# A change to a kernel

A Trainium2 kernel in raw Bass. Each change is traced through the code before it is run; then its result is given, and at the end why.

## The inputs

From the reference program:

~~~python
kernel_name = 'mk_sandwich_d1_jaxref_r8_b0f2b5'
~~~

The reference program's inputs, by name, type and shape:

~~~text
L0_attn_x: float32 [8, 256, 256]
L0_attn_Wq: float32 [256, 256]
L0_attn_Wk: float32 [256, 64]
L0_attn_Wv: float32 [256, 64]
L0_attn_Wo: float32 [256, 256]
L0_attn_b_out: float32 [256]
L0_ffn_w_router: float32 [8, 256]
L0_ffn_wg: float32 [8, 640, 256]
L0_ffn_wu: float32 [8, 640, 256]
L0_ffn_wd: float32 [8, 256, 640]
L0_ffn_sg: float32 [2, 640, 256]
L0_ffn_su: float32 [2, 640, 256]
L0_ffn_sd: float32 [2, 256, 640]
~~~

## The kernel

This version passes the check below. Parts that the changes do not touch are left out, as marked.

~~~python
from contextlib import ExitStack
import concourse.bass as bass
from concourse import mybir
F32 = mybir.dt.float32
F32R = mybir.dt.float32r
BF16 = mybir.dt.bfloat16
U32 = mybir.dt.uint32
ALU = mybir.AluOpType
ACT = mybir.ActivationFunctionType
AXX = mybir.AxisListType.X
P = 128
NB = 8
NT = 16
NG = 8
NE = 8
IC = 5
TG = 4
SUB = (2 * NT * P + NE * (P - 1)) // P
WIDE = (SUB - NE + 1) // 2
SLIM = SUB - 2 * WIDE
UNITS = [u for _, u in sorted([((2 * k + 1) / (2 * WIDE), (2 * k, 2)) for k in range(WIDE)] +
                              [((2 * j + 1) / (2 * SLIM), (2 * WIDE + j, 1)) for j in range(SLIM)])]
NK = len(UNITS)
DENSE = TG * IC
CHUNKS = [(0, c % IC, 1) for c in range(DENSE)]
for k in range(NK):
    CHUNKS += [(k + 1, m, 1) for m in range(IC)] if UNITS[k][1] == 2 else [(k + 1, 0, 2), (k + 1, 2, 2), (k + 1, 4, 1)]
LAST = len(CHUNKS)
CHUNKS += [(NK + 1, c % IC, 1) for c in range(DENSE)]
NC = len(CHUNKS)
AHEAD = 20000
PIECES = ((0, 2), (2, 4), (4, 5))
EPS = 1e-5
LEAD = 7
START = -24
LAGS = (8, 12)
LAG = 16
EARLY = 55
SOON = 16
SHARED = 8
WARM = {"mean": (12,), "f_qkv": (0, 0, 0, 34), "early": (14, 5, 4, 3, 3, 3, 3), "late": (6,)}
JOIN = 64
LAST4 = NT - 4
SCALE = 8 ** -0.5
NEVER = -1e30
FRONT = {"f_stats": -96, "f_dev": -93, "f_qkv": -78, "f_taken": -78, "f_rope": -74, "f_first": -69, "f_second": -67, "f_third":
# ... lines 47 to 51 left out
BACK = {"b_turn": 46, "b_turned": 45, "b_out": 53, "b_taken": 54, "b_dev": 55, "b_add": 57, "b_stats2": 61, "b_dev2": 63,
        "b_norm2": 66, "b_turn2": 70, "b_high": 69, "b_low": 68, "b_route": 75, "b_kept": 73}
ORDER = "x a 2 b d l s1 s0 m0 s2 w m1 v t V m2 m3 s3 T W"
PICKS = ((0, 14), (14, 2))
TAILS = (3, 2, 1, 2, 2, 3, 1, 1, 3, 3, 1, 2, 1, 3)
RANK, TOKEN, ROWS0 = 11, 17, 19.0
PICK = {3: [(0, 0)], 4: [(0, 1)], 5: [(0, 2), (0, 3), (0, 4)], 6: [(0, 5), (0, 6)], 7: [(0, 7), (0, 8)], 8: [(0, 9), (1, 0), (1,
        1)], 9: [(1, 2), (1, 3), (1, 4), (1, 5), (1, 6), (1, 7), (1, 8), (1, 9)]}
CHOOSE = {9: [0], 10: [1, 2, 3, 4, 5, 6, 7, 8], 12: [9, 10, 11, 12], 13: [13, 14], 14: [15], 15: [16, 17, 18, 19],
          17: [20, 21], 18: [22]}
def sequence(c):
    return CHUNKS[c][0]
def first_of(q):
    return [c[0] for c in CHUNKS].index(q)
def narrow(c):
    return DENSE <= c < LAST and UNITS[sequence(c) - 1][1] == 1
def wide_of(c):
    return 128 * CHUNKS[c][2] if narrow(c) else 256 if DENSE <= c < LAST else 512
def ends(c):
    return CHUNKS[c][1] + CHUNKS[c][2] == IC
def user(q, m):
    return max(c for c in range(NC) if CHUNKS[c][0] == q and CHUNKS[c][1] <= m < CHUNKS[c][1] + CHUNKS[c][2])
# ... lines 74 to 95 left out
def plan():
# ... lines 97 to 101 left out
    def sides(n):
        for b in range(NB):
            for stages, lag in (((FRONT0, FRONT1)[b] if b < 2 else FRONT, LAGS[b] if b < 2 else LAG), (BACK, 16)):
                for what, at in stages.items():
                    for T in range(2):
                        if n == max(32 * b + at + lag * T, 4 * START):
                            out.append((what, 2 * b + T))
                            if out[-1] == ("f_dev", 1):
                                out.append(("mean", 0))
# ... lines 111 to 165 left out
    for c in range(NC + 4):
# ... lines 167 to 207 left out
            m = c - LAST - 2
            out.extend(("mix", i) for i in ((2 * m - 4, 2 * m - 3) if m < 4 else (m,)))
        if c < NC + 1:
            out.extend(("finish", i) for i in done)
            done = stats[:2]
            stats = stats[2:]
            out.extend(("o_stats", i) for i in done)
        elif c == NC + 1:
            for t in range(4):
                out.append(("last", LAST4 + t))
                if t:
                    out.append(("scale", LAST4 + t - 1))
            out.extend(("finish", i) for i in (LAST4, LAST4 + 1, NT - 1, LAST4 + 2))
    return out
def banks(stages):
    use, after, lates, pair, count, ring, crossed = {}, {}, {}, {}, [0] * 8, [3, 4, 5, 6], 0
    for s in stages:
        if s[0] == "ring":
            ring = list(s[1])
        elif s[0] in ("mean", "f_qkv", "early", "late", "turn", "back", "b_turn", "b_out", "b_turn2", "b_route"):
            n = 2 if s[0] == "late" else 1
            b = min((b for b in ring if b + n - 1 in ring), key=lambda b: max(ring.index(b + m) for m in range(n)))
            wide = max(pair.get(b + m, 0) for m in range(n))
            for m in range(n):
                ring.remove(b + m)
                ring.append(b + m)
            if n == 2:
                lates[s[1]] = (b, count[b], count[b + 1], wide)
                pair[b] = pair[b + 1] = s[1] + 1
            else:
                count[b] += 1
                use[s] = (b, count[b])
                after[s] = wide
        elif s[0] == "up" and not DENSE <= s[1] < LAST:
            b = 2 * (s[1] % 2)
            for m in range(2):
                count[b + m] += 1
                use["up", s[1], m] = (b + m, count[b + m])
        elif s[0] == "up":
            b = s[1] % 4
            count[b] += 1
            use[s] = (b, count[b])
        elif s[0] in ("rank", "token", "xt", "cross"):
            b = 6 + crossed % 2
            crossed += 1
            count[b] += 1
            use[s] = (b, count[b])
        elif s[0] == "down" and CHUNKS[s[1]][1] == 0:
            for b in (4 + sequence(s[1]) % 2,) if DENSE <= s[1] < LAST else (4, 5, 6, 7) if s[1] == NC - IC else (4, 5):
                count[b] += 1
                use["down", s[1], b] = (b, count[b])
    return use, after, lates
class Waits:
    def __init__(self, eng):
        self.eng, self.known = eng, {}
    def wait_ge(self, sem, value):
        if value > self.known.get(sem, 0):
            self.eng.wait_ge(sem, value)
            self.known[sem] = value
def build(nc, x, xt, wqkv, wo, bout, wr, wsh, wa, wb, wc, rope, cf32, cbf, crf, out):
    ctx = ExitStack()
    with ctx:
        def sem(name):
            return ctx.enter_context(nc.semaphore(name))
        def sb(name, shape, dt, stack=ctx):
            return stack.enter_context(nc.sbuf_tensor(name, shape, dt))
        PS = ctx.enter_context(nc.psum_tensor("PS", [P, 4096], F32))
        def bank(b, lo=0, hi=512):
            return PS[:, 512 * b + lo:512 * b + hi]
        X1 = sb("X1", [P, NT, 256], F32)
        first = ExitStack()
        XT = sb("XT", [P, 2, NT * P], F32, first)
        first.close()
        XH = sb("XH", [P, 2, NT * P], F32R)
        XL = sb("XL", [P, 2, NT * P], F32R)
        RAW0 = sb("RAW0", [P, 3840], F32)
        BN = sb("BN", [P, 51, 6], F32)
        MV = sb("MV", [P, 51, 2], F32)
        VE = sb("VE", [P, 48], F32)
        RS = sb("RS", [P, 48], F32)
        mhalf = sb("mhalf", [P, 1], F32)
        CF = sb("CF", [P, 512], F32)
        identf = CF[:, 0:128]
        LT = CF[:, 128:192]
# ... lines 292 to 297 left out
        CR = sb("CR", [P, 256], BF16)
        ES = sb("ES", [P, NT, NE], F32)
        CMB = sb("CMB", [P, NT, NE], F32)
        WRF = sb("WRF", [P, 16], F32)
        WRX = sb("WRX", [P, 2, 2, 8], F32R)
        behind = ExitStack()
        CTX = sb("CTX", [P, 2, 2, 256], F32, behind)
        CTT = sb("CTT", [P, 2, 256], F32, behind)
        YY = sb("YY", [P, 2, 256], F32, behind)
        BO = sb("BO", [P, 256], F32, behind)
        WO = sb("WO", [P, 2, 256], F32, behind)
        BB = sb("BB", [1, 3, 256], BF16, behind)
        BR = sb("BR", [1, 2, 256], F32, behind)
        B3 = sb("B3", [P, 256], BF16, behind)
        ones3 = sb("ones3", [P, 128], BF16, behind)
        EW = sb("EW", [P, NT, 2 * NE], F32, behind)
# ... lines 314 to 317 left out
        def ab(name, shape, dt):
            return sb(name, shape, dt, att)
        QC = ab("QC", [P, 2, 32, 64], BF16)
        KC = ab("KC", [P, 2, NG, 2, 64], BF16)
        WQ = ab("WQ", [P, 2, 384], F32)
        ROPE = ab("ROPE", [P, 2, 16], F32)
        mean = ab("mean", [P, P], F32)
        RQ = ab("RQ", [P, 2, 384], F32)
        RA = ab("RA", [P, 2, 320], F32)
        RB = ab("RB", [P, 2, 320], F32)
        RR = ab("RR", [P, 2, 320], F32)
        RT = ab("RT", [P, 2, 320], F32)
        QT = ab("QT", [P, 3, 16, 256], BF16)
        KT = ab("KT", [P, 3, NG, 256], BF16)
        VZ = ab("VZ", [P, 4, 2, 4, 96], F32)
        YC = ab("YC", [P, 2, 256], F32)
        RC = ab("RC", [P, 2, 8], F32)
        NMT = ab("NMT", [48, 2, 256], BF16)
        NM = ab("NM", [P, 2, 2, 16], F32)
        NR = ab("NR", [P, 2, 16], F32)
        NBF = ab("NBF", [P, 2, 48], BF16)
        PF = ab("PF", [P, 3, 1536], F32)
        CB = ab("CB", [P, 166], BF16)
# ... lines 341 to 343 left out
        WH = [sb("WH0", [P, 3840], F32R)]
        WL = [sb("WL0", [P, 3840], F32R)]
        SS = sb("SS", [P, 2, 512], F32)
        HF = sb("HF", [P, 2, 512], F32)
        HH = sb("HH", [P, 4, 512], F32R)
        HL = sb("HL", [P, 4, 512], F32R)
        ACC = sb("ACC", [P, NT, 256], F32)
        early = ExitStack()
        RK = sb("RK", [P, 3, 1024], F32, early)
        E46 = sb("E46", [P, 2 * NT, SUB], BF16, early)
        OHV = sb("OHV", [P, 2 * NT, 2, SUB], BF16, early)
        ALO = sb("ALO", [P, 2 * NT, P], BF16, early)
        early.close()
        late = ExitStack()
        YG = sb("YG", [P, NT - 1, 2, 256], F32, late)
        late.close()
        RAW = [RAW0, RAW1]
        WH.append(sb("WH1", [P, 3840], F32R))
        WL.append(sb("WL1", [P, 3840], F32R))
        SG = sb("SG", [P, 3, 128], F32)
        SM = sb("SM", [P, 2, 16], F32)
        SELB = sb("SELB", [P, NT, NE], BF16)
        CNT = sb("CNT", [P, 8], F32)
        C64 = sb("C64", [P, 2, 8, 8], F32)
        NBK = sb("NBK", [P, 2, 8], F32)
        BASE = sb("BASE", [P, 2, 8], F32)
        CUM = sb("CUM", [P, 2, 8], F32)
        FST = sb("FST", [P, 2], F32)
        BACK1 = sb("BACK1", [P, 3, 8], F32)
        SL = sb("SL", [P, NT, NE], F32)
        EQ = sb("EQ", [P, NT, NE], F32)
        SAB = sb("SAB", [P, 2, NT], F32)
        SUMS = sb("SUMS", [P, NT], F32)
        WAB = sb("WAB", [P, 2, NT], F32)
        SIDX = sb("SIDX", [P, 2 * NT], U32)
        LOU = sb("LOU", [P, 2, 2 * NT], U32)
        LOF = sb("LOF", [P, 2, 2 * NT], F32)
        IDS = sb("IDS", [P, 2 * SUB], F32)
        XIDX = sb("XIDX", [P, SUB], U32)
        GE = sb("GE", [P, 2, NK, NE], F32)
        EB = sb("EB", [P, 2, NK], F32)
        WIDX = sb("WIDX", [P, NK], U32)
        XG = sb("XG", [P, 2, 2, 256], F32)
        XGH = sb("XGH", [P, 2, 512], F32R)
        XGL = sb("XGL", [P, 2, 512], F32R)
        YO = sb("YO", [P, 2, 2, 256], F32)
        XN2 = nc.dram_tensor("xn2", (NT * P, 256), F32, kind="Internal").ap()
        YS = nc.dram_tensor("ys", (SUB * P, 256), F32, kind="Internal").ap()
        full = [sem(f"full{b}") for b in range(8)]
        free = [sem(f"free{b}") for b in range(8)]
        d_x = [sem(f"d_x{b}") for b in range(NB)]
        d_q, d_k = ([sem(f"d_{n}{T}") for T in range(2)] for n in "qk")
        d_nm = [sem(f"d_nm{a}") for a in range(2)]
        d_cf, d_wq, d_rp, d_cb, d_wo, d_bo, d_wr, d_cr, d_out = (
            sem(n) for n in ("d_cf", "d_wq", "d_rp", "d_cb", "d_wo", "d_bo", "d_wr", "d_cr", "d_out"))
        d_raw = [[sem(f"d_raw{r}{k}") for k in range(3)] for r in range(2)]
        d_sh = [sem(f"d_sh{k}") for k in range(3)]
        d_xn, d_xg, d_ys = ([sem(f"{n}{k}") for k in range(2)] for n in ("d_xn", "d_xg", "d_ys"))
        d_yg = [sem(f"d_yg{i}") for i in range(NT)]
        picked = [sem(f"picked{k}") for k in range(2)]
        dn4, l_acc, o_z = sem("dn4"), sem("l_acc"), sem("o_z")
        l_nb, l_n = sem("l_nb"), sem("l_n")
        zero, bare = sem("zero"), sem("bare")
        wo_s, wo_c, d_b3 = sem("wo_s"), sem("wo_c"), sem("d_b3")
        f_st, f_mv, f_ve, f_rs = (sem(n) for n in ("f_st", "f_mv", "f_ve", "f_rs"))
        d_xt = [sem(f"d_xt{b}") for b in range(NB)]
        centred = sem("centred")
        b_y, b_ve, b_rs, b_x1 = (sem(n) for n in ("b_y", "b_ve", "b_rs", "b_x1"))
        c_st, c_mv, c_ve, c_rs, c_x2, c_xh, c_nb = (sem(n) for n in ("c_st", "c_mv", "c_ve", "c_rs", "c_x2", "c_xh", "c_nb"))
        o_st, o_mv, o_ve, o_rs, o_n, o_y = (sem(n) for n in ("o_st", "o_mv", "o_ve", "o_rs", "o_n", "o_y"))
        r_a, r_r = sem("r_a"), sem("r_r")
        q_1, q_2, q_3, q_4 = (sem(f"q_{k}") for k in range(1, 5))
        k_1, k_2, k_3, k_4, k_5 = (sem(f"k_{k}") for k in range(1, 6))
        v_1 = sem("v_1")
# ... lines 418 to 423 left out
        use, after, lates = banks(stages)
        def parts_of(i):
            T = i % 2
            r = RQ[:, T, :]
            return (T, r, VZ[:, (i // 2) % 4, T, :, :].rearrange("p a (m x) -> p a m x", x=48), r[:, 320:384].rearrange("p (a m d) -> p a m d", m=2, d=8),
                    RR[:, i % 2, :].rearrange("p (h d) -> p h d", d=8),
                    RT[:, i % 2, :].rearrange("p (h d) -> p h d", d=8),
                    QC[:, T, :, :].rearrange("p h (s d) -> p h s d", d=8),
                    KC[:, T, :, :, :].rearrange("p h u (s d) -> p h u s d", d=8))
        def dense(c):
            return not DENSE <= c < LAST
        def both(c, src):
            n = wide_of(c)
            if narrow(c):
                o = src[:, 0:2 * n].rearrange("p (i m f) -> p i m f", m=2, f=128)
                return o[:, :, 0, :], o[:, :, 1, :]
            return src[:, 0:n], src[:, 512 - n:512]
        def raw_of(q):
            return (q + 1) % 2 if q else 0
        def gathered(k):
            return 16 * sum(UNITS[j][1] for j in range(k % 2, k + 1, 2))
        def mixed(e, c):
            if 0 <= c:
                b, k = use["up", c, 1] if dense(c) else use["up", c]
                e.wait_ge(free[b], k)
        def lowered(e, c):
            if c >= 0 and narrow(c):
                read(e, ("cross", c))
            elif c >= 0:
                e.wait_ge(h_lo, sum(not narrow(k) for k in range(c + 1)))
        def turned_in(e, i):
            e.wait_ge(d_q[i % 2], 16 * (i // 2 + 1))
            e.wait_ge(d_k[i % 2], 16 * (i // 2 + 1))
        def read(e, key):
            if key in use:
                b, k = use[key]
                e.wait_ge(free[b], k)
        def made(e, key):
            if key in use:
                b, k = use[key]
                e.wait_ge(full[b], k)
# ... lines 465 to 468 left out
            def mm(o, l, r, start, stop=True):
                return eng.matmul(o, l, r, start=start, stop=stop, skip_group_check=True)
            def take(key):
                b, k = use[key]
                e.wait_ge(free[b], k - 1)
                e.wait_ge(n_m, after.get(key, 0))
                return b
            def half_turn(key, src, idn):
                c = take(key)
                for k in range(2):
                    t = eng.transpose(bank(c, 128 * k, 128 * k + 128), src[:, 128 * k:128 * k + 128], idn)
                t.then_inc(full[c], 1)
            def side(n, a, lo, hi):
                return KT[64 * a:64 * a + 64, n // 8 % 3, n % 8, lo:hi]
            def heads(n, a, lo, hi):
                g = n % 8
                return QT[64 * a:64 * a + 64, n // 8 % 3, 2 * g:2 * g + 2, lo:hi]
            def tops(k, c, a):
                for j in range(2):
                    at = 256 * j + 128 * a
                    t = mm(bank(c, at, at + 128), heads(k, a, 0, 128)[:, j, :], side(k, a, 0, 128), False)
                return t
            def corners(o):
                n = o.shape[1]
                for i in range(4):
                    own = slice(32 * i, 32 * i + 32)
                    mm(o[own, :, own], ident[own, own], corner[own, :].unsqueeze(1).broadcast_to([32, n, 32]), True, False)
            def early(k):
                turned_in(e, 2 * (k // 8))
                c = take(("early", k))
                corners(bank(c).rearrange("p (a t) -> p a t", a=4))
                if k < LEAD:
                    tops(k, c, 0).then_inc(top0, 1)
                    e.wait_ge(top0, k + 1)
                    tops(k, c, 1).then_inc(full[c], 1)
# ... lines 504 to 599 left out
            def cross(c):
                mixed(e, c)
                b = take(("cross", c))
                for i in range(CHUNKS[c][2]):
                    t = eng.transpose(bank(b, 128 * i, 128 * i + 128), HF[:, c % 2, 128 * i:128 * i + 128], identf)
                t.then_inc(full[b], 1)
# ... lines 606 to 626 left out
            def ranks():
                e.wait_ge(picked[0], 10)
                e.wait_ge(picked[1], 10)
                e.wait_ge(d_cr, 16)
                c = take(("rank", 0))
                mm(bank(c, 0, 128), CR[:, 0:128], SELB[:, :, :], True)
                for t in range(NT - 1):
                    mm(bank(c, 8 * t + 8, 128).rearrange("p (t e) -> p t e", e=8), CR[:, 128:256],
                       SELB[:, t, :].unsqueeze(1).broadcast_to([P, NT - 1 - t, NE]), False)
                for t in range(NT):
                    m = mm(bank(c, 128, 136), CR[:, 128:256], SELB[:, t, :], False)
                m.then_inc(full[c], 1)
            def tokens():
                e.wait_ge(rt, 20)
                c = take(("token", 0))
                for j in range(2 * NT):
                    m = mm(bank(c, 0, 2 * SUB), ALO[:, j, :], OHV[:, j, :, :].rearrange("p v s -> p (v s)"), j == 0, j == 2 * NT - 1)
                m.then_inc(full[c], 1)
            def turn_block(k):
                n = UNITS[k][1]
                e.wait_ge(d_xg[k % 2], gathered(k))
                c = take(("xt", k))
                for q in range(n):
                    for h in range(2):
                        at = 128 * n * h + 128 * q
                        t = eng.transpose(bank(c, at, at + 128), XG[:, k % 2, q, 128 * h:128 * h + 128], identf)
                t.then_inc(full[c], 1)
            def idle(s):
                counts = WARM[s[0]]
                for _ in range(counts[s[1]] if s[1] < len(counts) else 0):
                    mm(bank(7, 256, 384), mean[:, :], mean[:, :], True)
# ... lines 658 to 744 left out
        def _(eng):
            e = Waits(eng)
            eng.dma_start(WQ[:, :, :], wqkv.rearrange("(k p) n -> p k n", p=P)).then_inc(d_wq, 16)
            def copy(o, i):
                return eng.activation(o, i, ACT.Copy)
            e.wait_ge(zero, 1)
            copy(YC[:, 0, 0:1], mean[:, 0:1])
            for s in stages:
# ... lines 753 to 757 left out
                if what == "f_taken":
# ... lines 759 to 761 left out
                    e.wait_ge(v_1, i - 1)
                    eng.activation(RQ[:, i % 2, :], bank(c, 0, 384), ACT.Copy, scale=RS[:, i:i + 1]).then_inc(free[c], 1)
                elif what == "k_first":
                    T, r, vb, v, R, Rt, Q, K = parts_of(i)
# ... lines 766 to 779 left out
                elif what == "k_twice":
                    T = i % 2
# ... lines 782 to 788 left out
                elif what == "exp":
                    e.wait_ge(scored, 2 * i + 2)
                    e.wait_ge(pv, i - 2)
                    eng.activation(PF[:, i % 3, :], PS[:, 0:1536], ACT.Exp, scale=SCALE).then_inc(expd, 1)
                elif what == "weighed":
                    h = i
# ... lines 795 to 807 left out
                elif what == "b_norm2":
                    e.wait_ge(c_nb, i + 1)
                    eng.activation(YY[:, i % 2, :], X1[:, i, :], ACT.Identity, bias=BN[:, 16 + i, 1:2], scale=RS[:, 32 + i:33 + i]).then_inc(c_x2, 1)
                elif what == "b_high":
                    made(e, ("b_turn2", i))
# ... lines 813 to 853 left out
                elif what == "down" and not dense(i) and ends(i):
                    q = sequence(i) - 1
                    n = UNITS[q][1]
                    b, k = use["down", first_of(q + 1), 4 + sequence(i) % 2]
                    e.wait_ge(dn, i + 1)
                    if q >= 2:
                        e.wait_ge(d_ys[q % 2], 16 * (q // 2))
                    copy(YO[:, q % 2, 0:n, :].rearrange("p q d -> p (q d)"), bank(b, 0, 256 * n)).then_inc(free[b], 1)
                elif what == "scale":
                    e.wait_ge(l_nb, i - LAST4 + 1)
                    eng.activation(ACC[:, i, :], ACC[:, i, :], ACT.Identity, bias=VE[:, i:i + 1], scale=RS[:, i:i + 1]).then_inc(l_n, 1)
                elif what == "finish" and i == NT - 1:
                    e.wait_ge(o_z, 3)
                    eng.dma_start(out[128 * i:128 * i + 128, :], X1[:, i, :]).then_inc(d_out, 16)
                elif what == "pick" and s[2] == 1:
                    t0, n = PICKS[i]
                    e.wait_ge(picked[i], 1)
                    es = ES[:, t0:t0 + n, :].rearrange("p t e -> p (t e)")
                    eng.activation(es, es, ACT.Exp, scale=-1.0).then_inc(picked[i], 1)
        @block.vector
        def _(eng):
            e = Waits(eng)
            eng.memset(VZ[:, :, :, :, :], 0.0).then_inc(bare, 1)
            eng.memset(ones3[:, :], 0.0).then_inc(bare, 1)
            eng.memset(B3[:, :], 0.0).then_inc(bare, 1)
# ... lines 879 to 882 left out
            def normed(o, src, i):
                return eng.tensor_scalar(o, src, MV[:, i, 0:1], RS[:, i:i + 1], ALU.subtract, ALU.mult)
            def rope_part(i):
                T, r, vb, v, R, Rt, Q, K = parts_of(i)
                qk = r[:, 0:320].rearrange("p (h x d) -> p h x d", x=2, d=4)
                C = ROPE[:, T, 0:8].unsqueeze(1).broadcast_to([P, 40, 8])
                S = ROPE[:, T, 8:16].unsqueeze(1).broadcast_to([P, 40, 8]).rearrange("p h (x d) -> p h x d", d=4)
                rb = RB[:, T, :].rearrange("p (h x d) -> p h x d", x=2, d=4)
                read(e, ("f_qkv", i))
                e.wait_ge(d_rp, 16)
                eng.tensor_tensor(RA[:, T, :].rearrange("p (h d) -> p h d", d=8), r[:, 0:320].rearrange("p (h d) -> p h d", d=8), C, ALU.mult)
                eng.tensor_tensor(rb[:, :, 0, :], qk[:, :, 1, :], S[:, :, 0, :], ALU.mult)
                eng.tensor_tensor(rb[:, :, 1, :], qk[:, :, 0, :], S[:, :, 1, :], ALU.mult).then_inc(r_a, 1)
            def first(i):
                T, r, vb, v, R, Rt, Q, K = parts_of(i)
                e.wait_ge(r_a, i + 1)
                eng.tensor_tensor(RR[:, T, :], RA[:, T, :], RB[:, T, :], ALU.add).then_inc(r_r, 1)
                e.wait_ge(r_r, i + 1)
                e.wait_ge(zero, 4)
                if i >= SOON:
                    e.wait_ge(d_q[T], 16 * (i // 2))
                    eng.tensor_copy(Q[:, :, 0:3, :], R[:, 0:32, :].unsqueeze(2).broadcast_to([P, 32, 3, 8])).then_inc(q_1, 1)
            def second(i):
                T, r, vb, v, R, Rt, Q, K = parts_of(i)
                e.wait_ge(q_1, i + 1)
                eng.tensor_tensor(Rt[:, 0:32, :], R[:, 0:32, :], Q[:, :, 0, :], ALU.subtract).then_inc(q_2, 1)
                e.wait_ge(k_1, i + 1)
                eng.tensor_tensor(Rt[:, 32:40, :], R[:, 32:40, :], K[:, :, 0, 1, :], ALU.subtract).then_inc(k_2, 1)
            def third(i):
                T, r, vb, v, R, Rt, Q, K = parts_of(i)
                e.wait_ge(q_2, i + 1)
                if i >= SOON:
                    eng.tensor_copy(Q[:, :, 3:5, :], Rt[:, 0:32, :].unsqueeze(2).broadcast_to([P, 32, 2, 8])).then_inc(q_3, 1)
                e.wait_ge(q_3, i + 1)
                eng.tensor_tensor(Q[:, :, 5, :], Rt[:, 0:32, :], Q[:, :, 3, :], ALU.subtract).then_inc(q_4, 1)
            def fourth(i):
                T, r, vb, v, R, Rt, Q, K = parts_of(i)
                e.wait_ge(k_3, i + 1)
                eng.tensor_tensor(K[:, :, 0, 0, :], Rt[:, 32:40, :], K[:, :, 0, 2, :], ALU.subtract).then_inc(k_5, 1)
            def maxima(k, part):
                h, q = k // 4 % 2, k % 4
# ... lines 924 to 934 left out
            def divide(k):
                b, a = k // 4, k % 4
                c = use["back", k][0]
                src = bank(c, 0, 256).rearrange("p (t h x) -> p t h x", t=2, x=16)
                made(e, ("back", k))
                read(e, ("back", k - 1))
                eng.reciprocal(RC[:, :, :], src[:, :, :, 8]).then_inc(sums, 1)
                made(e, ("b_turn", 2 * b - 3))
                e.wait_ge(sums, k + 1)
                eng.tensor_tensor(CTX[:, b % 2, :, 64 * a:64 * a + 64].rearrange("p t (h d) -> p t h d", d=8), src[:, :, :, 0:8],
                                  RC[:, :, :].unsqueeze(3).broadcast_to([P, 2, 8, 8]), ALU.mult).then_inc(free[c], 1)
            def prepare(k):
                if k < 3:
# ... lines 948 to 950 left out
                    e.wait_ge(wo_s, 2 * k + 1)
                    eng.bn_aggr(MV[:, 48 + k, :], BN[:, 48 + k, :]).then_inc(wo_s, 1)
                    e.wait_ge(wo_s, 2 * k + 2)
                    eng.tensor_scalar(src[:, :], src[:, :], MV[:, 48 + k, 0:1], None, ALU.subtract, ALU.bypass).then_inc(wo_c, 1)
                elif k == 3:
                    e.wait_ge(wo_c, 3)
                    eng.tensor_copy(BB[:, 0, :], BO[0:1, :]).then_inc(wo_c, 1)
                    e.wait_ge(wo_c, 4)
                    eng.tensor_tensor(BR[:, 0, :], BO[0:1, :], BB[:, 0, :], ALU.subtract).then_inc(wo_c, 1)
                elif k == 4:
                    e.wait_ge(wo_c, 5)
                    eng.tensor_copy(BB[:, 1, :], BR[:, 0, :]).then_inc(wo_c, 1)
                    e.wait_ge(wo_c, 6)
                    eng.tensor_tensor(BB[:, 2, :], BR[:, 0, :], BB[:, 1, :], ALU.subtract).then_inc(wo_c, 1)
                elif k == 5:
                    w = WRF[:, :].rearrange("p (k e) -> p k e", e=8)
                    e.wait_ge(d_wr, 16)
                    eng.tensor_copy(WRX[:, :, 0, :], w).then_inc(wrs, 1)
                    e.wait_ge(wrs, 1)
                    eng.tensor_tensor(WRX[:, :, 1, :], w, WRX[:, :, 0, :].bitcast(F32), ALU.subtract).then_inc(wrs, 1)
            def pick(part, k):
                t0, n = PICKS[part]
# ... lines 973 to 1004 left out
            def places():
                te = "p (t e) -> p t e"
                c, n = use["rank", 0]
                rank = bank(c, 0, 128).rearrange(te, e=8)
                eng.scalar_tensor_tensor(out=CUM[:, :, :], in0=BASE[:, :, :], scalar=1.0 / 256, in1=NBK[:, :, :], op0=ALU.mult, op1=ALU.add).then_inc(lay, 1)
                eng.tensor_scalar(BACK1[:, 0, :], NBK[:, 0, :], 256.0, None, ALU.mult, ALU.bypass)
                eng.tensor_scalar(BACK1[:, 1, :], BASE[:, 1, :], 0.5, None, ALU.mult, ALU.bypass).then_inc(lay, 1)
                eng.tensor_tensor(SL[:, :, :], rank, BASE[:, 0, :].unsqueeze(1).broadcast_to([P, NT, NE]), ALU.add)
                e.wait_ge(lay, 3)
                eng.tensor_scalar(FST[:, 0:1], CUM[:, 0, 7:8], 2.0, float(SUB - NE), ALU.mult, ALU.max).then_inc(lay, 1)
                eng.tensor_tensor(EQ[:, :, :], rank, BACK1[:, 0, :].unsqueeze(1).broadcast_to([P, NT, NE]), ALU.is_ge).then_inc(free[c], 1)
                eng.scalar_tensor_tensor(out=BACK1[:, 2, :], in0=CUM[:, 0, :], scalar=-256.0, in1=BACK1[:, 1, :], op0=ALU.mult, op1=ALU.add).then_inc(lay, 1)
                e.wait_ge(lay, 4)
                eng.tensor_scalar(FST[:, 1:2], FST[:, 0:1], 128.0, None, ALU.mult, ALU.bypass).then_inc(lay, 1)
                e.wait_ge(lay, 6)
                eng.tensor_scalar(CUM[:, 1, :], CUM[:, 1, :], FST[:, 0:1], None, ALU.add, ALU.bypass)
                eng.tensor_scalar(BACK1[:, 1, :], BACK1[:, 2, :], FST[:, 1:2], None, ALU.add, ALU.bypass).then_inc(lay, 1)
                e.wait_ge(lay, 7)
                e.wait_ge(free[c], n)
# ... lines 1024 to 1028 left out
            def choose(k):
# ... lines 1030 to 1087 left out
                elif k == 13:
# ... lines 1089 to 1097 left out
                    e.wait_ge(rs_, 5)
                    eng.tensor_scalar(EB[:, 0, :], EB[:, 0, :], float(NE - 1), float(P), ALU.min, ALU.mult).then_inc(rs_, 1)
                    e.wait_ge(rs_, 6)
                    t = eng.tensor_scalar(WIDX[:, :], EB[:, 0, :], pcol, None, ALU.add, ALU.bypass)
# ... lines 1102 to 1116 left out
            def up(c):
# ... lines 1118 to 1127 left out
                if narrow(c):
                    hf, ss = (a.rearrange("p (i f) -> p i f", f=128) for a in (hf, ss))
                eng.tensor_tensor(hf, ss, both(c, bank(b))[1], ALU.mult).then_inc(free[b], 1)
            def combine(c):
                tg = (c if c < DENSE else c - LAST) // IC
# ... lines 1133 to 1144 left out
            def mix(i):
                tg, q = i // 4, i % 4
                b, k = use["down", IC * tg, 4 + q // 2]
                e.wait_ge(free[b], k)
                e.wait_ge(rt, 23)
                e.wait_ge(d_yg[i], 32)
                for k in range(2):
                    e.wait_ge(ymix, 2 * i + k)
                    eng.scalar_tensor_tensor(out=ACC[:, i, :], in0=YG[:, i % (NT - 1), k, :], scalar=WAB[:, k, i:i + 1], in1=ACC[:, i, :],
                                             op0=ALU.mult, op1=ALU.add).then_inc(ymix, 1)
            for s in stages:
                what, i = s[0], s[1]
                if what == "mean":
                    c = use[s][0]
                    made(e, s)
                    for k in range(2):
                        eng.tensor_tensor(WQ[:, k, :], WQ[:, k, :], bank(c, 0, 384), ALU.subtract).then_inc((centred, free[c])[k], 1)
                elif what == "f_stats":
                    e.wait_ge(d_x[i // 2], 16)
                    eng.bn_stats(BN[:, i, :], X1[:, i, :]).then_inc(f_st, 1)
                elif what == "f_dev":
                    e.wait_ge(f_st, i + 1)
                    eng.bn_aggr(MV[:, i, :], BN[:, i, :]).then_inc(f_mv, 1)
                elif what == "f_rope":
                    rope_part(i)
# ... lines 1170 to 1183 left out
                elif what == "b_add":
                    e.wait_ge(b_rs, i + 1)
                    e.wait_ge(b_y, i + 1)
                    eng.scalar_tensor_tensor(out=X1[:, i, :], in0=YY[:, i % 2, :], scalar=RS[:, 16 + i:17 + i], in1=X1[:, i, :],
                                             op0=ALU.mult, op1=ALU.add).then_inc(b_x1, 1)
                elif what == "b_stats2":
                    e.wait_ge(b_x1, i + 1)
                    eng.bn_stats(BN[:, 32 + i, :], X1[:, i, :]).then_inc(c_st, 1)
                elif what == "b_dev2":
                    e.wait_ge(c_st, i + 1)
                    eng.bn_aggr(MV[:, 32 + i, :], BN[:, 32 + i, :]).then_inc(c_mv, 1)
                elif what == "b_low":
                    c, k = use["b_turn2", i]
                    e.wait_ge(c_xh, i + 1)
                    eng.tensor_tensor(XL[:, :, 128 * i:128 * i + 128], bank(c, 0, 256).rearrange("p (k t) -> p k t", k=2),
                                      XH[:, :, 128 * i:128 * i + 128].bitcast(F32), ALU.subtract).then_inc(free[c], 1)
                elif what == "prepare":
                    prepare(i)
                elif what == "split":
                    q, m = s[1], s[2]
                    c = slice(768 * m, 768 * m + 768)
                    e.wait_ge(w_hi, IC * q + m + 1)
                    eng.tensor_tensor(WL[q % 2][:, c], RAW[raw_of(q)][:, c], WH[q % 2][:, c].bitcast(F32), ALU.subtract).then_inc(w_lo, 1)
                elif what == "pick" and s[2] != 1:
                    pick(i, s[2])
# ... lines 1209 to 1212 left out
                elif what == "hl":
                    n = wide_of(i)
                    e.wait_ge(h_hi, i + 1)
                    if narrow(i):
                        c = use["cross", i][0]
                        eng.tensor_tensor(HL[:, i % 4, 0:n], bank(c, 0, n), HH[:, i % 4, 0:n].bitcast(F32), ALU.subtract).then_inc(free[c], 1)
                    else:
                        eng.tensor_tensor(HL[:, i % 4, 0:n], HF[:, i % 2, 0:n], HH[:, i % 4, 0:n].bitcast(F32), ALU.subtract).then_inc(h_lo, 1)
                elif what == "xt":
                    c, k = use[s]
                    e.wait_ge(x_hi, i + 1)
                    n = 256 * UNITS[i][1]
                    eng.tensor_tensor(XGL[:, i % 2, 0:n], bank(c, 0, n), XGH[:, i % 2, 0:n].bitcast(F32), ALU.subtract).then_inc(free[c], 1)
                elif what == "mix":
                    mix(i)
# ... lines 1228 to 1232 left out
                elif what == "o_stats":
                    q = i % 4
                    b, k = use["down", LAST + IC * (i // 4), 4 + q // 2]
                    e.wait_ge(free[b], k)
                    eng.bn_stats(BN[:, i, :], ACC[:, i, :]).then_inc(o_st, 1)
                    e.wait_ge(o_st, i + 1)
                    eng.bn_aggr(MV[:, i, :], BN[:, i, :]).then_inc(o_mv, 1)
                elif what == "last":
                    t = i - LAST4
                    b = use["down", NC - IC, 4 + t][0]
                    e.wait_ge(dn4, t + 1)
                    e.wait_ge(ymix, 2 * i + 2)
                    eng.tensor_tensor(ACC[:, i, :], bank(b, 0, 256), ACC[:, i, :], ALU.add).then_inc(l_acc, 1)
                    e.wait_ge(l_acc, t + 1)
                    eng.bn_stats(BN[:, i, :], ACC[:, i, :]).then_inc(o_st, 1)
                    e.wait_ge(o_st, i + 1)
                    eng.bn_aggr(MV[:, i, :], BN[:, i, :]).then_inc(o_mv, 1)
                    if i == NT - 1:
                        e.wait_ge(o_mv, i + 1)
                        eng.tensor_scalar(ACC[:, i, :], ACC[:, i, :], MV[:, i, 0:1], None, ALU.subtract, ALU.bypass).then_inc(l_acc, 1)
                elif what == "scale":
                    e.wait_ge(o_rs, i + 1)
                    eng.tensor_scalar(VE[:, i:i + 1], MV[:, i, 0:1], RS[:, i:i + 1], -1.0, ALU.mult, ALU.mult).then_inc(l_nb, 1)
                elif what == "finish":
                    if i < LAST4:
                        e.wait_ge(o_rs, i + 1)
                        normed(ACC[:, i, :], ACC[:, i, :], i).then_inc(o_n, 1)
                    elif i < NT - 1:
                        e.wait_ge(l_n, i - LAST4 + 1)
                        eng.tensor_tensor(X1[:, i, :], X1[:, i, :], ACC[:, i, :], ALU.add).then_inc(o_z, 1)
                    else:
                        e.wait_ge(o_rs, NT)
                        e.wait_ge(l_acc, 5)
                        eng.scalar_tensor_tensor(out=X1[:, i, :], in0=ACC[:, i, :], scalar=RS[:, i:i + 1], in1=X1[:, i, :],
                                                 op0=ALU.mult, op1=ALU.add).then_inc(o_z, 1)
        @block.gpsimd
        def _(eng):
            e = Waits(eng)
            eng.memset(mean[:, :], 1.0 / 256).then_inc(zero, 1)
            eng.memset(mhalf[:, :], -0.5)
            eng.memset(QC[:, :, :, 48:64], 0.0).then_inc(zero, 1)
            eng.memset(KC[:, :, :, :, 48:64], 0.0).then_inc(zero, 1)
            e.wait_ge(zero, 3)
            eng.memset(KC[:, :, :, :, 48:51], 1.0)
            e.wait_ge(d_cb, 16)
            for T in range(2):
                own = slice(51 + 3 * T, 54 + 3 * T)
# ... lines 1280 to 1282 left out
            def deviation(i, ve, rs, k):
                eng.tensor_scalar(VE[:, i:i + 1], MV[:, i, 1:2], EPS, None, ALU.add, ALU.bypass).then_inc(ve, 1)
                e.wait_ge(ve, k + 1)
                eng.tensor_tensor(RS[:, i:i + 1], VE[:, i:i + 1], mhalf[:, :], ALU.pow).then_inc(rs, 1)
            def neg(m, part):
                src = NM[:, m % 2, :, :].rearrange("p t (i a) -> p t a i", a=2)
# ... lines 1289 to 1296 left out
                elif part == 1:
                    e.wait_ge(n_0, m + 1)
                    eng.tensor_tensor(nr, src, nb[:, :, :, 0, :], ALU.subtract).then_inc(n_1, 1)
                elif part == 2:
                    e.wait_ge(n_1, m + 1)
                    eng.tensor_copy(nb[:, :, :, 1, :], nr).then_inc(n_2, 1)
                else:
                    e.wait_ge(n_2, m + 1)
                    eng.tensor_tensor(nb[:, :, :, 2, :], nr, nb[:, :, :, 1, :], ALU.subtract).then_inc(n_3, 1)
            def weights(q, k):
                lo, hi = PIECES[k]
                e.wait_ge(w_idx, 1)
                if q == 2:
                    made(e, ("token", 0))
                else:
                    e.wait_ge(w_lo, IC * (q - 2 if q > 2 else 0) + hi)
                eng.indirect_dma_start(RAW[raw_of(q)][:, 768 * lo:768 * hi], None, (wa, wb, wc)[k],
                                       bass.IndirectOffsetOnAxis(ap=WIDX[:, q - 1:q], axis=0)).then_inc(d_raw[q % 2][k], 16)
            def block_rows(k):
                e.wait_ge(rt, 21)
                for t in range(2):
                    e.wait_ge(d_xn[t], 16 * NT // 2)
                if k >= 2:
                    made(e, ("xt", k - 2))
                u, n = UNITS[k]
                for q in range(n):
                    eng.indirect_dma_start(XG[:, k % 2, q, :], None, XN2,
                                           bass.IndirectOffsetOnAxis(ap=XIDX[:, u + q:u + q + 1], axis=0)).then_inc(d_xg[k % 2], 16)
            def results(i):
                e.wait_ge(d_ys[0], 16 * ((NK + 1) // 2))
                e.wait_ge(d_ys[1], 16 * (NK // 2))
                e.wait_ge(dn, LAST)
                if i == NT - 1:
                    e.wait_ge(ymix, 2)
                for k in range(2):
                    eng.indirect_dma_start(YG[:, i % (NT - 1), k, :], None, YS,
                                           bass.IndirectOffsetOnAxis(ap=SIDX[:, NT * k + i:NT * k + i + 1], axis=0)).then_inc(d_yg[i], 16)
            def causal(n):
                e.wait_ge(expd, n + 1)
                for o in (PF[:, n % 3, 0:1024].rearrange("p (h t) -> p h t", t=256)[:, :, 0:128],
                          PF[:, n % 3, 1024:1536].rearrange("p (h t) -> p h t", t=128)):
                    eng.affine_select(out=o, in_=o, pattern=[[0, 4], [1, 128]], base=0, channel_multiplier=-1,
                                      compare_op=ALU.is_ge, fill=0.0).then_inc(zeroed, 1)
            for s in stages:
# ... lines 1341 to 1354 left out
                elif what == "b_dev":
                    read(e, ("b_out", i))
                    eng.tensor_scalar(VE[:, 16 + i:17 + i], BN[:, 16 + i, 0:1], 1.0 / 256, EPS, ALU.mult, ALU.add).then_inc(b_ve, 1)
                    e.wait_ge(b_ve, i + 1)
                    eng.tensor_tensor(RS[:, 16 + i:17 + i], VE[:, 16 + i:17 + i], mhalf[:, :], ALU.pow).then_inc(b_rs, 1)
                elif what == "b_dev2":
                    e.wait_ge(c_mv, i + 1)
                    deviation(32 + i, c_ve, c_rs, i)
                    e.wait_ge(c_rs, i + 1)
                    eng.tensor_scalar(BN[:, 16 + i, 1:2], MV[:, 32 + i, 0:1], RS[:, 32 + i:33 + i], -1.0, ALU.mult, ALU.mult).then_inc(c_nb, 1)
                elif s == ("choose", 13):
                    for k in range(3):
# ... lines 1367 to 1369 left out
                    block_rows(1)
                    for k in range(3):
                        weights(2, k)
                elif what == "split" and 0 < i < NK - 1 and s[2] in (1, 3, 4):
                    weights(i + 2, s[2] // 2)
                elif what == "xt" and i < NK - 2:
                    block_rows(i + 2)
                elif what == "mix" and i == 0:
                    for t in range(4):
                        results(t)
                elif what == "mix" and i < NT - 3:
                    results(i + 3)
                elif what in ("o_stats", "last"):
                    e.wait_ge(o_mv, i + 1)
                    deviation(i, o_ve, o_rs, i)
                elif what == "finish" and i < LAST4:
                    e.wait_ge(o_n, i + 1)
                    eng.tensor_tensor(X1[:, i, :], X1[:, i, :], ACC[:, i, :], ALU.add).then_inc(o_y, 1)
        @block.sync
        def _(eng):
            e = Waits(eng)
            def load_x(b):
                eng.dma_start(X1[:, 2 * b:2 * b + 2, :],
                              x[256 * b:256 * b + 256, :].rearrange("(t p) d -> p t d", p=P)).then_inc(d_x[b], 16)
            def load_xt(b):
                eng.dma_start(XT[:, :, 256 * b:256 * b + 256],
                              xt[:, 256 * b:256 * b + 256].rearrange("(k p) t -> p k t", p=P)).then_inc(d_xt[b], 16)
# ... lines 1397 to 1403 left out
            def constants():
                eng.dma_start(CF[:, :], cf32).then_inc(d_cf, 16)
                eng.dma_start(WO[:, :, :], wo.rearrange("(k p) n -> p k n", p=P)).then_inc(d_wo, 16)
                eng.dma_start(BO[:, :], bout).then_inc(d_bo, 16)
                eng.dma_start(WRF[:, :], wr).then_inc(d_wr, 16)
                eng.dma_start(CR[:, :].bitcast(mybir.dt.uint16), crf).then_inc(d_cr, 16)
            def shared(j, q, k):
                lo, hi = PIECES[k]
                if q:
                    e.wait_ge(w_lo, IC * (NK - 1) + hi)
                eng.dma_start(RAW[raw_of(q)][:, 768 * lo:768 * hi], wsh[j, :, 768 * lo:768 * hi]).then_inc(d_sh[k], 16)
            for s in stages:
# ... lines 1416 to 1450 left out
                    q = sequence(i) - 1
                    u, n = UNITS[q]
                    b, k = use["down", first_of(q + 1), 4 + sequence(i) % 2]
                    e.wait_ge(free[b], k)
                    eng.dma_start(YS[P * u:P * (u + n), :].rearrange("(q p) d -> p q d", p=P), YO[:, q % 2, 0:n, :]).then_inc(d_ys[q % 2], 16)
                elif what == "split" and i == NK - 1 and s[2] == 4:
                    for k in range(3):
                        shared(1, NK + 1, k)
                elif what == "finish" and i < NT - 1:
                    if i < LAST4:
                        e.wait_ge(o_y, i + 1)
                    else:
                        e.wait_ge(o_z, 4 if i == NT - 2 else i - LAST4 + 1)
                    eng.dma_start(out[128 * i:128 * i + 128, :], X1[:, i, :]).then_inc(d_out, 16)
            eng.wait_ge(d_out, 16 * NT)
def _constants():
    import numpy as np
    inv = np.float32(1.0) / np.float32([1.0, 10.0, 100.0, 1000.0])
    ang = (np.arange(256, dtype=np.float32)[:, None] * inv[None, :]).astype(np.float32).astype(np.float64)
    c, s = np.cos(ang), np.sin(ang)
    rope = np.concatenate([c, c, -s, s], 1).astype(np.float32)
    rope = np.ascontiguousarray(rope.reshape(2, 128, 16).transpose(1, 0, 2))
    cf = np.zeros((128, 512), np.float32)
    cf[:, :128] = np.eye(128)
    cf[:, 128:192] = np.tril(np.ones((8, 8)), -1).reshape(1, 64)
    cf[:, 192:320] = np.arange(128)
    cf[:, 320] = np.arange(128)
    cf[:, 321:353] = np.tile(np.arange(16), 2)
    cf[:, 425:433] = 256 * np.arange(8) + 128
    cf[:, 433:441] = 256 * np.arange(8)
    cf[:, 441:441 + NK] = np.float32([u + n - 1 for u, n in UNITS]) / 2
    cf[:, 441 + NK:441 + 2 * NK] = np.float32([u + n - 1 for u, n in UNITS])
    cf[:, 361:425] = 256 * np.tril(np.ones((8, 8)), -1).reshape(1, 64)
    own = np.arange(128)[:, None] // 32
    j = np.arange(1, 4)[None, :]
    cb = np.concatenate([np.eye(128), np.tile(np.triu(np.full((32, 32), NEVER), 1), (4, 1)), own < j, np.where(own == j, NEVER, 0)], 1)
    cr = np.concatenate([np.triu(np.ones((128, 128)), 1), np.ones((128, 128))], 1)
    def bits(a):
        return (np.ascontiguousarray(a.astype(np.float32)).view(np.uint32) >> 16).astype(np.uint16)
    return rope, cf, bits(cb), bits(cr)
def kernel(L0_attn_x, L0_attn_Wq, L0_attn_Wk, L0_attn_Wv, L0_attn_Wo, L0_attn_b_out, L0_ffn_w_router,
# ... lines 1492 to 1521 left out
    for name, a in data.items():
        a = np.ascontiguousarray(a)
        arrays["in_" + name] = a
        args.append(nc.dram_tensor("in_" + name, a.shape, mybir.dt.from_np(a.dtype), kind="ExternalInput").ap())
    args.append(nc.dram_tensor("out_0", (2048, 256), F32, kind="ExternalOutput").ap())
# ... lines 1527 to 1530 left out
~~~

## The check

Each version is built for the chip and then run in the instruction-level simulator with its race detector on. The run must end, and the outputs must be finite and agree with the reference within bounds. A version can fail by a data race, a semaphore race, a deadlock, NaN or inf, wrong values, a read of memory that it has not written, or a refusal by the build. The simulator fills memory that was never written with NaN and refuses most reads of bytes that still belong to an earlier tile. The race detector takes semaphore waits and drains, with what follows from them, as order. Queue order serves between TensorE's matmuls and transposes, except in the row-tile case below; on another engine it does not order a compute instruction's write after an earlier compute instruction's read, whatever the distance. It also counts as data races, when nothing orders them, two engines on one PSUM bank and 32-partition quadrant, reads included; two matmuls from different row tiles of one tiling mode into one bank and quadrant; and two Pool instructions in which different Q7 cores both read or both write the same 16 partitions, the cores being counted from each operand's start partition. A wait on an engine's compute instruction covers its earlier compute instructions. Most reads of SBUF or PSUM bytes last written under another tensor's name are refused, padding included.

## Change 1, to the kernel above

~~~diff
--- before.py
+++ after.py
@@ -217,7 +217,7 @@
                 out.append(("last", LAST4 + t))
                 if t:
                     out.append(("scale", LAST4 + t - 1))
-            out.extend(("finish", i) for i in (LAST4, LAST4 + 1, NT - 1, LAST4 + 2))
+            out.extend((("finish", LAST4), ("finish", LAST4 + 1), ("scale", NT - 1), ("finish", LAST4 + 2), ("finish", NT - 1)))
     return out
 def banks(stages):
     use, after, lates, pair, count, ring, crossed = {}, {}, {}, {}, [0] * 8, [3, 4, 5, 6], 0
@@ -402,7 +402,7 @@
         d_yg = [sem(f"d_yg{i}") for i in range(NT)]
         picked = [sem(f"picked{k}") for k in range(2)]
         dn4, l_acc, o_z = sem("dn4"), sem("l_acc"), sem("o_z")
-        l_nb, l_n = sem("l_nb"), sem("l_n")
+        l_ve, l_nb, l_n = sem("l_ve"), sem("l_nb"), sem("l_n")
         zero, bare = sem("zero"), sem("bare")
         wo_s, wo_c, d_b3 = sem("wo_s"), sem("wo_c"), sem("d_b3")
         f_st, f_mv, f_ve, f_rs = (sem(n) for n in ("f_st", "f_mv", "f_ve", "f_rs"))
@@ -863,7 +863,7 @@
                     e.wait_ge(l_nb, i - LAST4 + 1)
                     eng.activation(ACC[:, i, :], ACC[:, i, :], ACT.Identity, bias=VE[:, i:i + 1], scale=RS[:, i:i + 1]).then_inc(l_n, 1)
                 elif what == "finish" and i == NT - 1:
-                    e.wait_ge(o_z, 3)
+                    e.wait_ge(o_z, 4)
                     eng.dma_start(out[128 * i:128 * i + 128, :], X1[:, i, :]).then_inc(d_out, 16)
                 elif what == "pick" and s[2] == 1:
                     t0, n = PICKS[i]
@@ -1249,7 +1249,7 @@
                     eng.bn_aggr(MV[:, i, :], BN[:, i, :]).then_inc(o_mv, 1)
                     if i == NT - 1:
                         e.wait_ge(o_mv, i + 1)
-                        eng.tensor_scalar(ACC[:, i, :], ACC[:, i, :], MV[:, i, 0:1], None, ALU.subtract, ALU.bypass).then_inc(l_acc, 1)
+                        eng.tensor_scalar(VE[:, i:i + 1], MV[:, i, 1:2], EPS, None, ALU.add, ALU.bypass).then_inc(l_ve, 1)
                 elif what == "scale":
                     e.wait_ge(o_rs, i + 1)
                     eng.tensor_scalar(VE[:, i:i + 1], MV[:, i, 0:1], RS[:, i:i + 1], -1.0, ALU.mult, ALU.mult).then_inc(l_nb, 1)
@@ -1257,14 +1257,9 @@
                     if i < LAST4:
                         e.wait_ge(o_rs, i + 1)
                         normed(ACC[:, i, :], ACC[:, i, :], i).then_inc(o_n, 1)
-                    elif i < NT - 1:
+                    else:
                         e.wait_ge(l_n, i - LAST4 + 1)
                         eng.tensor_tensor(X1[:, i, :], X1[:, i, :], ACC[:, i, :], ALU.add).then_inc(o_z, 1)
-                    else:
-                        e.wait_ge(o_rs, NT)
-                        e.wait_ge(l_acc, 5)
-                        eng.scalar_tensor_tensor(out=X1[:, i, :], in0=ACC[:, i, :], scalar=RS[:, i:i + 1], in1=X1[:, i, :],
-                                                 op0=ALU.mult, op1=ALU.add).then_inc(o_z, 1)
         @block.gpsimd
         def _(eng):
             e = Waits(eng)
@@ -1379,6 +1374,9 @@
                         results(t)
                 elif what == "mix" and i < NT - 3:
                     results(i + 3)
+                elif what == "last" and i == NT - 1:
+                    e.wait_ge(l_ve, 1)
+                    eng.tensor_tensor(RS[:, i:i + 1], VE[:, i:i + 1], mhalf[:, :], ALU.pow).then_inc(o_rs, 1)
                 elif what in ("o_stats", "last"):
                     e.wait_ge(o_mv, i + 1)
                     deviation(i, o_ve, o_rs, i)
@@ -1460,7 +1458,7 @@
                     if i < LAST4:
                         e.wait_ge(o_y, i + 1)
                     else:
-                        e.wait_ge(o_z, 4 if i == NT - 2 else i - LAST4 + 1)
+                        e.wait_ge(o_z, i - LAST4 + 1)
                     eng.dma_start(out[128 * i:128 * i + 128, :], X1[:, i, :]).then_inc(d_out, 16)
             eng.wait_ge(d_out, 16 * NT)
 def _constants():
~~~

### Trace

1. Hunks in order.
- `plan`: the tail after the four `last` stages becomes finish 12, finish 13, scale 15, finish 14, finish 15. `("scale", 15)` is new.
- Semaphores: `l_ve` is added.
- Scalar: the output DMA of tile 15 waits `o_z` 4 instead of 3.
- Vector `last` 15: the in-place centring of `ACC[:, 15, :]` (fifth `l_acc` increment) is replaced by a write of `VE[:, 15:16]` from `MV[:, 15, 1:2]`, incrementing `l_ve`.
- Vector `finish`: tile 15 takes the `l_n` path with a plain add; the `scalar_tensor_tensor` branch and its waits on `o_rs` 16 and `l_acc` 5 go.
- GpSimd: `last` 15 waits `l_ve` 1 and does only the power into `RS[:, 15:16]`, incrementing `o_rs`.
- Sync: tile 14 waits `o_z` 3 instead of 4.

2. The stage list, by hand with LAST4 = 12: last 12, last 13, scale 12, last 14, scale 13, last 15, scale 14, then finish 12, finish 13, scale 15, finish 14, finish 15. The new `extend` is given one tuple of five pairs, so every entry is a `(name, index)` pair like the others. `banks` has no branch for `scale` or `finish`, so no PSUM bank count moves. Tile 15 has exactly one `scale` stage and one `finish` stage.

3. Is the semaphore total in danger? The printed list, with about six lines left out, comes to roughly 125, and the Trainium skill's overview gives 256 on the core, of which some are reserved. One more name likely fits, unless the hidden lines hold many more. `l_ve` has one incrementer (Vector, once) and one waiter (GpSimd, value 1), so no other increment can meet that wait.

4. Vector at `last` 15. The lines are `bn_aggr(MV[:, i, :], ...).then_inc(o_mv, 1)`, `e.wait_ge(o_mv, i + 1)`, then `tensor_scalar(VE[:, i:i + 1], MV[:, i, 1:2], EPS, None, ALU.add, ALU.bypass).then_inc(l_ve, 1)`. The variance read comes after a completion wait on its writer, which matters because the VectorE page of the Trainium skill says the pipeline drain does not make a same-engine read-after-write safe. The operands are fp32 SBUF columns and an immediate, the same form that `deviation` uses for variance plus EPS. This is legal.

5. Can the Vector write of `VE[:, 15:16]` hit an earlier GpSimd access to that column? The front's deviation lines are left out, but any GpSimd use of the column precedes the tail in GpSimd's stage order. Vector passes `scale` 13 before `last` 15, and there it waits `o_rs` 14. That value is posted by GpSimd's power for tile 13, and a wait on an engine's compute instruction covers its earlier compute instructions. So every front access to column 15 is complete. GpSimd's own `last` 14 may run at the same moment, but it writes column 14, which is different bytes. Closed by `e.wait_ge(o_rs, i + 1)` in scale 13.

6. GpSimd at `last` 15. The new branch stands before `elif what in ("o_stats", "last")`, so tile 15 takes it and the general branch is skipped. It waits `l_ve` 1, reads column 15 of VE and `mhalf`, and writes column 15 of RS.
- `mhalf` was set by `eng.memset(mhalf[:, :], -0.5)`. The later `e.wait_ge(zero, 3)` needs GpSimd's following memsets, so that write is covered.
- RS column 15 has old front readers. Each was ahead of Vector's tail through `free` and the later chain. The old version's write waited `o_mv` 16, and `l_ve` 1 comes after Vector's own wait on `o_mv` 16, so no edge is lost.
- `o_rs` reaches 16 after fifteen `deviation` calls and this one. `o_ve` stops at 15. Its only printed waiter is `deviation`, whose wait at k = 14 is for 15. No count is left short.

7. Vector at `scale` 15: `e.wait_ge(o_rs, i + 1)` waits 16, then the tensor_scalar overwrites VE column 15 with −mean·rs and increments `l_nb` to 4. Is the overwrite safe against GpSimd's power, which reads the same column? `o_rs` 16 is that power's own completion, so yes. The earlier Vector write of the column is ordered too, through `l_ve` to GpSimd and back through `o_rs`. The per-partition operand `RS[:, 15:16]` is finished by the same wait.

8. Scalar at `scale` 15: `e.wait_ge(l_nb, i - LAST4 + 1)` is 4, followed by an in-place activation on `ACC[:, 15, :]` with bias VE and scale RS. ACC tile 15 was written by Vector's add with `l_acc` 4 and read by `bn_stats`. Both precede the `l_nb` instruction on Vector and are covered by the wait. RS comes from GpSimd, and Vector waited `o_rs` 16 before issuing that instruction, so the order is transitive. The removed centring no longer touches ACC, so the input is uncentred, and ACTIVATE's scale·in + bias gives rs·acc − mean·rs, which is the normalised row. Centring is not done twice. `l_n` becomes 4.

9. Vector at `finish` 15: the wait is `l_n` 4, then `X1 + ACC` into X1, `o_z` 4. The removed `o_rs` 16 and `l_acc` 5 waits protected reads of RS and the centred ACC. RS is no longer read here, and ACC is covered by `l_n` 4. No other printed line waits for `l_acc` 5, since `last` asks for at most t + 1 = 4. X1 tile 15 is read and written by one instruction, as before, and its last old readers lie in the back half.

10. Does any cycle form? Vector needs `o_rs` 16 at scale 15, GpSimd needs `l_ve` 1, and Vector gave that at last 15, which is earlier in Vector's order. Scalar goes scale 12, 13, 14, 15 and then its DMA. Vector's finish 12 needs `l_n` 1, fed by `l_nb` 1 from scale 12. Finish 13 needs `l_n` 2. Finish 14 needs `l_n` 3, whose `l_nb` 3 came from scale 14 ahead of finish 12. Finish 15 needs `l_n` 4, whose `l_nb` 4 came from scale 15 two stages before. All waits point backward.

11. Output counts: `o_z` is now posted in the order 12, 13, 14, 15 as 1, 2, 3, 4, by Vector only. Sync waits 1, 2, 3 for tiles 12 to 14, and Scalar waits 4 for tile 15. The old 3 and 4 belonged to the swapped order, and both waits moved with it. `d_out` still gets sixteen DMAs, and `eng.wait_ge(d_out, 16 * NT)` is met.

12. The hidden lines of `down` and `places` hold nothing that this change reaches by a printed name. No fault was found. The riskiest new access is Vector's second write of `VE[:, 15:16]` against GpSimd's read for the power, and `e.wait_ge(o_rs, i + 1)` at scale 15 closes it. Values differ only by rounding. The forecast is a pass.

Verdict before the run: it passes the check (chance of passing: 95 in 100).

### Result

The version passed the check. It also gave the right result on a Trainium2 chip.

## Why change 1 passed

A near version failed with a semaphore race:

~~~text
SemaphoreRace: DVE (I-10782) increments semaphore 208:o_ve from 15 to 16 and is not ordered after Pool (I-12067)'s wait for it >= 15, which can be met by Pool (I-12065) (incremented it to 15) and also by this update: on hardware the wait may pass after either.
~~~

From that version to this one:

~~~diff
--- before.py
+++ after.py
@@ -403,5 +403,5 @@
         picked = [sem(f"picked{k}") for k in range(2)]
         dn4, l_acc, o_z = sem("dn4"), sem("l_acc"), sem("o_z")
-        l_nb, l_n = sem("l_nb"), sem("l_n")
+        l_ve, l_nb, l_n = sem("l_ve"), sem("l_nb"), sem("l_n")
         zero, bare = sem("zero"), sem("bare")
         wo_s, wo_c, d_b3 = sem("wo_s"), sem("wo_c"), sem("d_b3")
@@ -1250,5 +1250,5 @@
                     if i == NT - 1:
                         e.wait_ge(o_mv, i + 1)
-                        eng.tensor_scalar(VE[:, i:i + 1], MV[:, i, 1:2], EPS, None, ALU.add, ALU.bypass).then_inc(o_ve, 1)
+                        eng.tensor_scalar(VE[:, i:i + 1], MV[:, i, 1:2], EPS, None, ALU.add, ALU.bypass).then_inc(l_ve, 1)
                 elif what == "scale":
                     e.wait_ge(o_rs, i + 1)
@@ -1376,5 +1376,5 @@
                     results(i + 3)
                 elif what == "last" and i == NT - 1:
-                    e.wait_ge(o_ve, NT)
+                    e.wait_ge(l_ve, 1)
                     eng.tensor_tensor(RS[:, i:i + 1], VE[:, i:i + 1], mhalf[:, :], ALU.pow).then_inc(o_rs, 1)
                 elif what in ("o_stats", "last"):
~~~

The fragile place is the handover of tile 15's variance-plus-EPS add from Pool to Vector. For every earlier tile, Pool does this add in `deviation`, which increments `o_ve` and then waits `e.wait_ge(ve, k + 1)`. For tile 14 that wait is for 15.

Vector reaches its own add after `scale` 13, which needs only `o_rs` 14. Nothing makes it follow Pool's wait for tile 14, or Pool's fifteenth increment, which that wait counts. An increment of `o_ve` there could supply the fifteenth count in place of Pool's.

The near version did exactly that, with `.then_inc(o_ve, 1)` on Vector and `e.wait_ge(o_ve, NT)` on Pool. The message names DVE I-10782, Pool I-12067's wait for >= 15 and Pool I-12065's increment. I-12067 is likely tile 14's power. It could then read its `VE` column before the add lands; that harm is not run.

The passing version uses `.then_inc(l_ve, 1)` and `e.wait_ge(l_ve, 1)`, so each semaphore has one incrementing engine. In the original kernel `deviation(15, ...)` did the add on Pool, so Pool alone incremented `o_ve`.

The deciding rule comes from the message: a wait must not be satisfiable by a different increment that is ordered after neither the wait nor the increments that it counts. The reuse of column 15 is closed separately by `e.wait_ge(o_rs, i + 1)` at `scale` 15.

The trace in hindsight. The forecast was right. Step 3 decided it: `l_ve` has "one incrementer (Vector, once) and one waiter (GpSimd, value 1)", and step 6 added that `o_ve` stops at 15 with the wait for 15 at k = 14. The trace did not say that sharing `o_ve` would break that wait. Recounted: 125 printed semaphores, `l_nb` and `l_n` reach 4, `o_rs` reaches 16, `o_z` waits are 1, 2, 3 and 4. Steps 6 and 9 rested partly on unprinted or untraced chains for old readers of `RS` and `X1`; the pass leaves no reported race there.

To carry over. When one step of a counted sequence moves to another engine, check whether its increment can satisfy an earlier wait on the same semaphore when nothing orders it after that wait or after the increments that the wait counts; a separate semaphore, as here, removes that alternative.
